# A change to a kernel

A Trainium2 kernel in raw Bass. Each change is traced through the code before it is run; then its result is given, and at the end why.

## The reference

~~~python
import numpy as np
import jax
import jax.numpy as jnp
def _softmax(x, axis=-1):
    return jax.nn.softmax(x, axis=axis)
def _gelu(x):
    return jax.nn.gelu(x, approximate=True)
def _silu(x):
    return jax.nn.silu(x)
def _sigmoid(x):
    return jax.nn.sigmoid(x)
def _layernorm(x, axis=-1, eps=1e-05):
    m = jnp.mean(x, axis=axis, keepdims=True)
    v = jnp.var(x, axis=axis, keepdims=True)
    return (x - m) / jnp.sqrt(v + eps)
def _scatter_add(tgt, idx, src, axis=0):
    return tgt.at[idx].add(src)
def _segment_sum(src, seg, n):
    return jax.ops.segment_sum(src, seg, n)
kernel_name = 'mk_prb_d1_jaxref_r8_ecffe5'
def setup_inputs(seed: int=0):
    np.random.seed(seed)
    _w = jnp.asarray
    def _L0_attn_setup():
        import jax, jax.numpy as jnp
        import numpy as np
        NEG = 10000.0
        key = jax.random.key(seed)
        ks = jax.random.split(key, 5)
        B, S, D = (2, 256, 128)
        std = 1.0 / np.sqrt(D)
        return {'x': jax.random.normal(ks[0], (B, S, D), dtype=jnp.float32), 'Wq': jax.random.normal(ks[1], (D, D), dtype=jnp.float32) * std, 'bq': jnp.zeros((D,), jnp.float32), 'Wk': jax.random.normal(ks[2], (D, D), dtype=jnp.float32) * std, 'bk': jnp.zeros((D,), jnp.float32), 'Wv': jax.random.normal(ks[3], (D, D), dtype=jnp.float32) * std, 'bv': jnp.zeros((D,), jnp.float32), 'Wo': jax.random.normal(ks[4], (D, D), dtype=jnp.float32) * std, 'bo': jnp.zeros((D,), jnp.float32)}
    _L0_attn_in = _L0_attn_setup()
    def _L0_ffn_setup():
        import jax, jax.numpy as jnp
        import numpy as np
        BLOCK = 16
        _GRID = jnp.array([0.0, 0.5, 1.0, 1.5, 2.0, 3.0, 4.0, 6.0], dtype=jnp.float32)
        _MID = jnp.array([0.25, 0.75, 1.25, 1.75, 2.5, 3.5, 5.0], dtype=jnp.float32)
        def fp4_quant_dequant(x):
            shape = x.shape
            xb = x.reshape(shape[:-1] + (shape[-1] // BLOCK, BLOCK))
            scale = jnp.max(jnp.abs(xb), axis=-1, keepdims=True) / 6.0
            scale = jnp.maximum(scale, jnp.float32(1e-12))
            xn = xb / scale
            idx = jnp.searchsorted(_MID, jnp.abs(xn))
            q = _GRID[idx] * jnp.sign(xn) * scale
            return q.reshape(shape)
        def fp4_linear(x, w):
            xq = fp4_quant_dequant(x)
            wq = fp4_quant_dequant(w)
            return jnp.einsum('bsk,nk->bsn', xq, wq)
        key = jax.random.key(seed)
        k1, k2, k3, k4 = jax.random.split(key, 4)
        H, I = (128, 352)
        x = jax.random.normal(k1, (4, 512, H), dtype=jnp.float32)
        w_gate = jax.random.normal(k2, (I, H), dtype=jnp.float32) * 0.02
        w_up = jax.random.normal(k3, (I, H), dtype=jnp.float32) * 0.02
        w_down = jax.random.normal(k4, (H, I), dtype=jnp.float32) * 0.02
        return {'x': x, 'w_gate': w_gate, 'w_up': w_up, 'w_down': w_down}
    _L0_ffn_in = _L0_ffn_setup()
    _d = {'L0_attn_x': _L0_attn_in['x'], 'L0_attn_Wq': _L0_attn_in['Wq'], 'L0_attn_bq': _L0_attn_in['bq'], 'L0_attn_Wk': _L0_attn_in['Wk'], 'L0_attn_bk': _L0_attn_in['bk'], 'L0_attn_Wv': _L0_attn_in['Wv'], 'L0_attn_bv': _L0_attn_in['bv'], 'L0_attn_Wo': _L0_attn_in['Wo'], 'L0_attn_bo': _L0_attn_in['bo'], 'L0_ffn_w_gate': _L0_ffn_in['w_gate'], 'L0_ffn_w_up': _L0_ffn_in['w_up'], 'L0_ffn_w_down': _L0_ffn_in['w_down']}
    _x0 = _d['L0_attn_x']
    _d['L0_attn_x'] = jax.random.normal(jax.random.fold_in(jax.random.key(seed), 1), (2, 1024, 128), dtype=_x0.dtype)
    del _x0
    return _d
def reference(L0_attn_x, L0_attn_Wq, L0_attn_bq, L0_attn_Wk, L0_attn_bk, L0_attn_Wv, L0_attn_bv, L0_attn_Wo, L0_attn_bo, L0_ffn_w_gate, L0_ffn_w_up, L0_ffn_w_down):
    def _L0_attn_ref(x, Wq, bq, Wk, bk, Wv, bv, Wo, bo):
        import jax, jax.numpy as jnp
        import numpy as np
        NEG = 10000.0
        q = jax.nn.relu(x @ Wq + bq)
        k = jax.nn.relu(x @ Wk + bk)
        v = jax.nn.relu(x @ Wv + bv)
        D = q.shape[-1]
        e = jnp.einsum('bqd,bkd->bqk', q, k) / jnp.sqrt(jnp.float32(D))
        S = e.shape[-1]
        causal = (jnp.arange(S)[None, :] > jnp.arange(S)[:, None]).astype(e.dtype)
        e = e - NEG * causal[None, :, :]
        e = jnp.exp(e - jnp.max(e, axis=-1, keepdims=True))
        attn = e / jnp.sum(e, axis=-1, keepdims=True)
        y = jnp.einsum('bqk,bkd->bqd', attn, v)
        return jax.nn.relu(y @ Wo + bo)
    def _L0_ffn_ref(x, w_gate, w_up, w_down):
        import jax, jax.numpy as jnp
        import numpy as np
        BLOCK = 16
        _GRID = jnp.array([0.0, 0.5, 1.0, 1.5, 2.0, 3.0, 4.0, 6.0], dtype=jnp.float32)
        _MID = jnp.array([0.25, 0.75, 1.25, 1.75, 2.5, 3.5, 5.0], dtype=jnp.float32)
        def fp4_quant_dequant(x):
            shape = x.shape
            xb = x.reshape(shape[:-1] + (shape[-1] // BLOCK, BLOCK))
            scale = jnp.max(jnp.abs(xb), axis=-1, keepdims=True) / 6.0
            scale = jnp.maximum(scale, jnp.float32(1e-12))
            xn = xb / scale
            idx = jnp.searchsorted(_MID, jnp.abs(xn))
            q = _GRID[idx] * jnp.sign(xn) * scale
            return q.reshape(shape)
        def fp4_linear(x, w):
            xq = fp4_quant_dequant(x)
            wq = fp4_quant_dequant(w)
            return jnp.einsum('bsk,nk->bsn', xq, wq)
        gate = fp4_linear(x, w_gate)
        y = fp4_linear(x, w_up)
        h = jax.nn.silu(gate) * y
        return fp4_linear(h, w_down)
    x = L0_attn_x
    xn = _layernorm(x, axis=-1)
    x = x + _L0_attn_ref(xn, L0_attn_Wq, L0_attn_bq, L0_attn_Wk, L0_attn_bk, L0_attn_Wv, L0_attn_bv, L0_attn_Wo, L0_attn_bo) + _L0_ffn_ref(xn, L0_ffn_w_gate, L0_ffn_w_up, L0_ffn_w_down)
    return x
_drawn_inputs = setup_inputs
def setup_inputs(seed=0):
    import zlib
    import numpy as np
    out = dict(_drawn_inputs(seed))
    spreads = {'L0_attn_bq': (0.0, 0.8),
     'L0_attn_bk': (0.0, 0.8),
     'L0_attn_bv': (0.0, 0.478),
     'L0_attn_bo': (0.0, 0.285)}
    factors = {'L0_attn_Wq': 3.824,
     'L0_attn_Wk': 3.247,
     'L0_ffn_w_gate': 5.767,
     'L0_ffn_w_up': 5.491,
     'L0_ffn_w_down': 5.509}
    for name, (base, spread) in spreads.items():
        noise = np.random.default_rng([zlib.crc32(name.encode()), seed]).standard_normal(out[name].shape)
        drawn = base * np.exp(spread * noise) if base else spread * noise
        out[name] = jnp.asarray(drawn.astype(out[name].dtype))
    for name, factor in factors.items():
        out[name] = (out[name] * factor).astype(out[name].dtype)
    return out
~~~

## The kernel

This version passes the check below. Parts that the changes do not touch are left out, as marked.

~~~python
from contextlib import ExitStack
import concourse.bass as bass
from concourse import mybir
ALU = mybir.AluOpType
ACT = mybir.ActivationFunctionType
AX = mybir.AxisListType
F32 = mybir.dt.float32
F32R = mybir.dt.float32r
BF16 = mybir.dt.bfloat16
I32 = mybir.dt.int32
P = 128
BLOCK = 16
PER_CHUNK = 4
CHUNK = PER_CHUNK * P
LN_EPS = 1e-5
SCALE_FLOOR = 1e-12
TIE = 1.0 + 2.0 ** -21
SHIFT = 2.0 ** 22
LEAST = 1.5 * 2.0 ** 22
NEG_HIGH, NEG_LOW = -9984.0, -16.0
RSQRT_MAGIC = 1597463007.0
def layer_kernel(nc, x, wq, bq, wk, bk, wv, bv, wo, bo, w_gate, w_up, w_down, out):
    batches, seq, d = x.shape
    inner = w_gate.shape[0]
    tiles = batches * seq // P
    per_batch = seq // P
    chunks = tiles // PER_CHUNK
# ... lines 28 to 35 left out
    out_rows = out.rearrange("b s d -> (b s) d").rearrange("(t p) d -> p t d", p=P)
    order = [0, 1, 2, 3, 4, 7, 6, 8, 5, 9, 15, 10, 14, 11, 13, 12]
    steps = tiles + 3
    qkv_of_step = {0: [("xnT", 1), ("qT", 1)], 1: [("kT", 1), ("vT", 1)], 2: [("v", 1)],
                   3: [("xnT", 2), ("qT", 2)], 4: [("kT", 2), ("vT", 2)], 5: [("v", 2), ("xnT", 3)],
                   6: [("qT", 3), ("kT", 3)], 7: [("vT", 3)], 8: [("v", 3)]}
    low_of_step = {1: ("q", 1), 2: ("k", 1), 4: ("q", 2), 5: ("k", 2), 7: ("q", 3), 8: ("k", 3)}
    layer_norm_of_step = {1: 2, 4: 3}
    quantised_from_step = {1: 0, 2: 3, 3: 7}
    assert tiles == 16 and per_batch == 8 and sorted(order) == list(range(tiles))
    def keys_of(p):
        return order[p] % per_batch + 1
    def halves(p):
        return -(-keys_of(p) // 4)
    def quantised_chunk(i, part):
        return next((c for c, first in quantised_from_step.items() if first + part == i), None)
    fills = [(k, 0) for k in ("xnT", "qT", "kT", "vT", "v", "wgT", "wuT", "xqT")]
    for i in range(steps):
        if 1 <= i <= tiles:
            fills += [(f"pT{h}", i - 1) for h in range(halves(i - 1))]
# ... lines 56 to 69 left out
    with ExitStack() as ctx:
        def sb(name, shape, dt=F32):
            return ctx.enter_context(nc.sbuf_tensor(name, shape, dt))
        def sem(name):
            return ctx.enter_context(nc.semaphore(name))
        x_sb = sb("x_sb", [P, tiles, d])
        wq_sb, wk_sb, wv_sb, wo_sb = (sb(n, [P, d]) for n in ("wq_sb", "wk_sb", "wv_sb", "wo_sb"))
        bq_col, bk_col, bv_col, bq_scaled = (sb(n, [P, 1]) for n in ("bq_col", "bk_col", "bv_col", "bq_scaled"))
        bo_all = sb("bo_all", [P, d])
# ... lines 79 to 84 left out
        xq_high, xq_low = sb("xq_high", [P, tiles * P], F32R), sb("xq_low", [P, tiles * P], F32R)
# ... lines 86 to 92 left out
        mean_var = sb("mean_var", [P, tiles, 2])
        neg_mean = sb("neg_mean", [P, tiles])
        var_eps = sb("var_eps", [P, tiles])
        rstd = sb("rstd", [P, 2, tiles])
        newton = sb("newton", [P, 2, tiles])
# ... lines 98 to 101 left out
        xq_T = sb("xq_T", [P, 2, CHUNK])
        x_stat = sb("x_stat", [P, chunks, 4, blocks_x])
        q_T = sb("q_T", [P, tiles * P])
        k_T = sb("k_T", [P, tiles * P])
        v_T = sb("v_T", [P, CHUNK])
        v_sb = sb("v_sb", [P, tiles * d])
        neg_max = sb("neg_max", [P, tiles])
        row_sum = sb("row_sum", [P, tiles])
# ... lines 110 to 125 left out
        scores = ctx.enter_context(nc.psum_tensor("scores", [P, seq], F32))
        gate = ctx.enter_context(nc.psum_tensor("gate", [P, 512], F32))
        up = ctx.enter_context(nc.psum_tensor("up", [P, 512], F32))
        z_ps = ctx.enter_context(nc.psum_tensor("z_ps", [P, 512], F32))
        shared = [ctx.enter_context(nc.psum_tensor(f"shared{n}", [P, 512], F32)) for n in range(3)]
# ... lines 131 to 133 left out
        x_loaded = [sem(f"x_loaded{c}") for c in range(chunks)]
        ffn_weights_loaded = [sem(f"ffn_weights_loaded{n}") for n in range(3)]
        attn_weights_loaded = sem("attn_weights_loaded")
        bo_loaded = sem("bo_loaded")
        wo_loaded = sem("wo_loaded")
        cleared = sem("cleared")
        rows_cleared = sem("rows_cleared")
# ... lines 141 to 144 left out
        stats_done = sem("stats_done")
        rstd_steps = sem("rstd_steps")
        xn_done = sem("xn_done")
        rstd_done = sem("rstd_done")
# ... lines 149 to 162 left out
            def __init__(self, kind, src, norm, magic, rounded, q, stat, factor):
                self.src, self.norm, self.magic, self.rounded, self.q, self.stat = src, norm, magic, rounded, q, stat
                self.factor = factor
                self.amax_done = sem(f"{kind}_amax_done")
                self.scales_done = sem(f"{kind}_scales_done")
                self.inverse_done = sem(f"{kind}_inverse_done")
                self.normed_done = sem(f"{kind}_normed_done")
                self.magic_done = sem(f"{kind}_magic_done")
                self.sum_done = sem(f"{kind}_sum_done")
                self.rounded_done = sem(f"{kind}_rounded_done")
                self.quantised_done = sem(f"{kind}_quantised_done")
        def by_block(ap):
            return ap.rearrange("p (b j) -> p b j", j=BLOCK)
        def spread(ap, n):
            return ap.rearrange("p (b o) -> p b o", o=1).to_broadcast([P, n, BLOCK])
        wide = [padded, padded, inner]
        w_quant = Quant("w", [w_raw[:, n, :wide[n]] for n in range(3)], [w_norm[:, n, :wide[n]] for n in range(3)],
                        [w_magic[:, n, :wide[n]] for n in range(3)], [w_norm[:, n, :wide[n]] for n in range(3)],
                        [w_q[:, n, :wide[n]] for n in range(3)],
                        [[w_stat[:, n, k, :wide[n] // BLOCK] for k in range(4)] for n in range(3)], 1.0)
        def of_chunk(t):
            return [t[:, c * CHUNK:(c + 1) * CHUNK] for c in range(chunks)]
        x_quant = Quant("x", of_chunk(xn), of_chunk(x_norm), of_chunk(x_magic), of_chunk(x_norm), of_chunk(x_norm),
                        [[x_stat[:, c, k, :] for k in range(4)] for c in range(chunks)], 1.0)
        h_quant = Quant("h", [h_sb[:, i % 2, :] for i in range(tiles)], [h_norm[:, i % 2, :] for i in range(tiles)],
                        [h_magic[:, i % 2, :] for i in range(tiles)], [h_round[:, i % 2, :] for i in range(tiles)],
                        [h_q[:, i % 2, :inner] for i in range(tiles)],
                        [[h_stat[:, i % 2, k, :] for k in range(4)] for i in range(tiles)], 2.0)
        def tile_cols(t, i):
            return t[:, i * P:(i + 1) * P]
        block = ctx.enter_context(nc.Block())
        @block.sync
        def _(sp):
            for c in range(chunks):
                sp.dma_start(x_sb[:, c * PER_CHUNK:(c + 1) * PER_CHUNK, :],
                             x_rows[:, c * PER_CHUNK:(c + 1) * PER_CHUNK, :]).then_inc(x_loaded[c], 16)
                if c == 0:
                    for t, w in ((wq_sb, wq), (wk_sb, wk), (wv_sb, wv)):
                        sp.dma_start(t[:, :], w).then_inc(attn_weights_loaded, 16)
                    for t, b in ((bq_col, bq), (bk_col, bk), (bv_col, bv)):
                        sp.dma_start(t[:, :], b.rearrange("(p o) -> p o", o=1)).then_inc(attn_weights_loaded, 16)
                    sp.dma_start(wo_sb[:, :], wo).then_inc(wo_loaded, 16)
            sp.dma_start(bo_all[:, :], bo.rearrange("(o n) -> o n", o=1).to_broadcast([P, d])).then_inc(bo_loaded, 16)
            for n, t in enumerate(out_order):
                sp.wait_ge(out_done, n + 1)
                sp.dma_start(out_rows[:, t, :], x_ffn[:, t, :]).then_inc(stored, 16)
            sp.wait_ge(stored, 16 * tiles)
        @block.gpsimd
        def _(pool):
            pool.memset(w_q[:, 2, inner:padded], 0.0).then_inc(cleared, 1)
            pool.memset(h_q[:, :, inner:padded], 0.0).then_inc(cleared, 1)
            pool.memset(ident[:, :], 0.0).then_inc(cleared, 1)
            pool.memset(ident_bf[:, :], 0.0).then_inc(cleared, 1)
            pool.memset(mask[:, :, :], 0.0).then_inc(cleared, 1)
            pool.wait_ge(cleared, 5)
            for t in (ident, ident_bf):
                pool.affine_select(out=t[:, :], in_=t[:, :], compare_op=ALU.not_equal, fill=1.0, base=0,
                                   pattern=[[-1, P]], channel_multiplier=1).then_inc(constants_ready, 1)
            for n, value in enumerate((NEG_HIGH, NEG_LOW)):
                pool.affine_select(out=mask[:, n, :], in_=mask[:, n, :], compare_op=ALU.is_ge, fill=value, base=0,
                                   pattern=[[-1, P]], channel_multiplier=1).then_inc(constants_ready, 1)
            def normalise(q, j):
                pool.wait_ge(q.inverse_done, j + 1)
                if q is h_quant and j >= 2:
                    pool.wait_ge(q.rounded_done, j - 1)
                n = q.stat[j][2].shape[1]
                pool.tensor_tensor(by_block(q.norm[j]), by_block(q.src[j]), spread(q.stat[j][2], n),
                                   ALU.mult).then_inc(q.normed_done, 1)
            def dequantise(q, j):
                pool.wait_ge(q.rounded_done, j + 1)
                if q is h_quant and j >= 2:
                    pool.wait_ge(bank_filled, place[("hT", j - 2)] + 1)
                n = q.stat[j][3].shape[1]
                pool.tensor_tensor(by_block(q.q[j]), by_block(q.rounded[j]), spread(q.stat[j][3], n),
                                   ALU.mult).then_inc(q.quantised_done, 1)
            def add_ffn(i):
                pool.wait_ge(bank_copied, place[("down", i)] + 1)
                pool.tensor_tensor(x_ffn[:, i, :], ffn_sb[:, i % 2, :], x_sb[:, i, :],
                                   ALU.add).then_inc(xffn_done, 1)
            def layer_norm(c):
                pool.wait_ge(rstd_done, 1)
                for t in range(c * PER_CHUNK, (c + 1) * PER_CHUNK):
                    pool.tensor_scalar(tile_cols(xn, t), x_sb[:, t, :], neg_mean[:, t:t + 1], rstd[:, 1, t:t + 1],
                                       ALU.add, ALU.mult).then_inc(xn_done, 1)
            def low_part(low, full, high, key, done):
                pool.wait_ge(bank_copied, place[key] + 1)
                pool.tensor_tensor(low, full, high.bitcast(F32), ALU.subtract).then_inc(done, 1)
            def low_weights(n, key):
                low_part(w_low[:, n, :], w_T[:, n, :], w_high[:, n, :], (key, 0), w_low_done)
            def low_xq(c):
                cols = slice(c * CHUNK, (c + 1) * CHUNK)
                low_part(xq_low[:, cols], xq_T[:, c % 2, :], xq_high[:, cols], ("xqT", c), xq_low_done)
            def low_qk(which, c):
                cols = slice(c * CHUNK, (c + 1) * CHUNK)
                if which == "q":
                    low_part(q_low[:, cols], q_T[:, cols], q_high[:, cols], ("qT", c), qk_low_done)
                else:
                    low_part(k_low[:, cols], k_T[:, cols], k_high[:, cols], ("kT", c), qk_low_done)
# ... lines 261 to 263 left out
            dequantise(w_quant, 0)
            dequantise(w_quant, 1)
            dequantise(x_quant, 0)
            low_qk("q", 0)
            low_qk("k", 0)
            low_weights(0, "wgT")
            low_weights(1, "wuT")
            layer_norm(1)
            low_xq(0)
            normalise(w_quant, 2)
            for i in range(steps):
                if 1 <= i <= tiles:
                    dequantise(h_quant, i - 1)
# ... lines 277 to 293 left out
        def _(act):
# ... lines 295 to 299 left out
            act.dma_start(w_raw[:, 2, 0:inner], w_down).then_inc(ffn_weights_loaded[2], 16)
            def empty(key, dst, src=slice(0, CHUNK), func=ACT.Copy, high=None, **kw):
                n = place[key]
                act.wait_ge(bank_filled, n + 1)
                if high is not None:
                    act.activation(high, shared[n % 3][:, src], func, **kw)
                act.activation(dst, shared[n % 3][:, src], func, **kw).then_inc(bank_copied, 1)
            def magic(q, j):
                act.wait_ge(q.normed_done, j + 1)
                if q is h_quant and j >= 2:
                    act.wait_ge(q.rounded_done, j - 1)
                act.activation(q.magic[j], q.norm[j], ACT.Abs, scale=SHIFT).then_inc(q.magic_done, 1)
            def empty_qkv(kind, c):
                cols = slice(c * CHUNK, (c + 1) * CHUNK)
                if kind == "xnT":
                    empty(("xnT", c), xn_T[:, c % 2, :])
                if kind == "qT":
                    empty(("qT", c), q_T[:, cols], func=ACT.Relu, high=q_high[:, cols], bias=bq_scaled[:, :],
                          scale=e_scale)
                if kind == "kT":
                    empty(("kT", c), k_T[:, cols], func=ACT.Relu, high=k_high[:, cols], bias=bk_col[:, :])
                if kind == "vT":
                    empty(("vT", c), v_T[:, :], func=ACT.Relu, bias=bv_col[:, :])
                if kind == "v":
                    empty(("v", c), v_sb[:, cols])
            act.wait_ge(attn_weights_loaded, 16 * 6)
            act.activation(bq_scaled[:, :], bq_col[:, :], ACT.Copy, scale=e_scale).then_inc(bias_scaled, 1)
            act.wait_ge(bias_scaled, 1)
            empty_qkv("xnT", 0)
            magic(w_quant, 0)
            magic(w_quant, 1)
            empty_qkv("qT", 0)
            magic(x_quant, 0)
            empty_qkv("kT", 0)
            empty_qkv("vT", 0)
            empty_qkv("v", 0)
            empty(("wgT", 0), w_T[:, 0, :], slice(0, padded), high=w_high[:, 0, :])
            empty(("wuT", 0), w_T[:, 1, :], slice(0, padded), high=w_high[:, 1, :])
            empty(("xqT", 0), xq_T[:, 0, :], high=xq_high[:, 0:CHUNK])
            for i in range(steps):
                if 1 <= i <= tiles:
                    p = i - 1
                    if p >= 2:
                        act.wait_ge(bank_filled, place[("yT", p - 2)] + 1)
                    for h in range(halves(p)):
                        width = min(keys_of(p) * P - h * 512, 512)
                        empty((f"pT{h}", p), p_T[:, p % 2, h * 512:h * 512 + width], slice(0, width))
                if 3 <= i <= tiles + 2:
                    j = i - 3
                    if j >= 2:
                        act.wait_ge(xffn_done, j - 1)
                    empty(("down", j), ffn_sb[:, j % 2, :], slice(0, P))
                if i < tiles:
                    width = keys_of(i) * P
                    act.wait_ge(max_done, i + 1)
                    if i >= 2:
                        act.wait_ge(bank_filled, place[(f"pT{halves(i - 2) - 1}", i - 2)] + 1)
                    act.activation(p_sb[:, i % 2, :width], scores[:, :width], ACT.Exp, bias=neg_max[:, i:i + 1],
                                   scale=1.0, accum_out=row_sum[:, i:i + 1]).then_inc(exp_done, 1)
                    act.wait_ge(gate_up_done, i + 1)
                    if i >= 2:
                        act.wait_ge(gated_done, i - 1)
# ... lines 362 to 373 left out
                if 1 <= i <= tiles:
                    p = i - 1
                    if p >= 2:
                        act.wait_ge(z_done, p - 1)
                    empty(("yT", p), y_T[:, p % 2, :], slice(0, P))
                if i == 1:
# ... lines 380 to 382 left out
                if quantised_chunk(i, 3) is not None:
                    c = quantised_chunk(i, 3)
                    cols = slice(c * CHUNK, (c + 1) * CHUNK)
                    if c >= 2:
                        act.wait_ge(xq_low_done, c - 1)
                    empty(("xqT", c), xq_T[:, c % 2, :], high=xq_high[:, cols])
        @block.vector
        def _(dve):
            def block_max(q, j):
                dve.tensor_reduce(q.stat[j][0], by_block(q.src[j]), AX.X, ALU.max,
                                  apply_absolute_value=True).then_inc(q.amax_done, 1)
            def layer_stats(first, last):
                for c in range(first // PER_CHUNK, last // PER_CHUNK):
                    dve.wait_ge(x_loaded[c], 16)
                    for t in range(c * PER_CHUNK, (c + 1) * PER_CHUNK):
                        dve.bn_stats(stats[:, t, :], x_sb[:, t, :]).then_inc(stats_done, 1)
                for t in range(first, last):
                    dve.wait_ge(stats_done, last + first if first == 0 else 2 * first + (last - first))
                    dve.bn_aggr(mean_var[:, t, :], stats[:, t, :]).then_inc(stats_done, 1)
                dve.wait_ge(stats_done, 2 * last)
                base = 0 if first == 0 else 12
                cols = slice(first, last)
                v, half = var_eps[:, cols], newton[:, 0, cols]
                count = [base]
                def then(ins, fill=None):
                    count[0] += 1
                    ins.then_inc(rstd_steps, 1)
                    if fill is not None and first == 0:
                        dve.wait_ge(ffn_weights_loaded[fill], 32 if fill < 2 else 16)
                        block_max(w_quant, fill)
                    dve.wait_ge(rstd_steps, count[0])
                then(dve.tensor_scalar(v, mean_var[:, cols, 1], LN_EPS, None, ALU.add))
                then(dve.tensor_scalar(half.bitcast(I32), v.bitcast(I32), 1, None, ALU.logical_shift_right))
                then(dve.tensor_scalar(rstd[:, 0, cols].bitcast(I32), half.bitcast(I32), -1.0, RSQRT_MAGIC,
                                       ALU.mult, ALU.add))
                for k in range(3):
                    y, new = rstd[:, k % 2, cols], rstd[:, (k + 1) % 2, cols]
                    then(dve.tensor_tensor(newton[:, 0, cols], y, y, ALU.mult), fill=k)
                    then(dve.scalar_tensor_tensor(newton[:, 1, cols], newton[:, 0, cols], -0.5, v, ALU.mult, ALU.mult))
                    then(dve.scalar_tensor_tensor(new, newton[:, 1, cols], 1.5, y, ALU.add, ALU.mult))
                if first > 0:
                    dve.tensor_scalar(neg_mean[:, cols], mean_var[:, cols, 0], -1.0, None,
                                      ALU.mult).then_inc(rstd_done, 1)
            def layer_norm(c):
                for t in range(c * PER_CHUNK, (c + 1) * PER_CHUNK):
                    dve.tensor_scalar(tile_cols(xn, t), x_sb[:, t, :], mean_var[:, t, 0:1], rstd[:, 1, t:t + 1],
                                      ALU.subtract, ALU.mult).then_inc(xn_done, 1)
            def block_scales(q, j):
                amax, larger, inverse, negative = q.stat[j]
                f = q.factor
                dve.wait_ge(q.amax_done, j + 1)
                dve.tensor_scalar(larger, amax, TIE / 6.0, TIE * SCALE_FLOOR * f, ALU.mult,
                                  ALU.max).then_inc(q.scales_done, 1)
                if q is h_quant and j >= 2:
                    dve.wait_ge(q.quantised_done, j - 1)
                dve.tensor_scalar(negative, amax, -1.0 / (6.0 * f), -SCALE_FLOOR, ALU.mult,
                                  ALU.min).then_inc(q.scales_done, 1)
            def block_inverse(q, j):
                dve.wait_ge(q.scales_done, 2 * j + 1)
                dve.reciprocal(q.stat[j][2], q.stat[j][1]).then_inc(q.inverse_done, 1)
            def add_magic(q, j):
                dve.wait_ge(q.magic_done, j + 1)
                if q is h_quant and j >= 2:
                    dve.wait_ge(q.quantised_done, j - 1)
                dve.scalar_tensor_tensor(q.rounded[j], q.magic[j], LEAST, q.norm[j], ALU.max,
                                         ALU.add).then_inc(q.sum_done, 1)
            def take_magic(q, j):
                dve.wait_ge(q.sum_done, j + 1)
                dve.scalar_tensor_tensor(q.rounded[j], q.magic[j], LEAST, q.rounded[j], ALU.max,
                                         ALU.subtract).then_inc(q.rounded_done, 1)
            dve.memset(w_raw[last_part:P, 0:2, (k_parts - 1) * P:padded], 0.0).then_inc(rows_cleared, 1)
            dve.wait_ge(rows_cleared, 1)
            layer_stats(0, PER_CHUNK)
            layer_norm(0)
            block_scales(w_quant, 0)
            block_scales(w_quant, 1)
            block_inverse(w_quant, 0)
            block_inverse(w_quant, 1)
            dve.wait_ge(xn_done, PER_CHUNK)
            block_max(x_quant, 0)
            block_scales(x_quant, 0)
            block_scales(w_quant, 2)
            block_inverse(x_quant, 0)
            block_inverse(w_quant, 2)
            add_magic(w_quant, 0)
            add_magic(w_quant, 1)
            take_magic(w_quant, 0)
            take_magic(w_quant, 1)
            add_magic(x_quant, 0)
            take_magic(x_quant, 0)
            layer_stats(PER_CHUNK, tiles)
            for i in range(steps):
                if 2 <= i <= tiles + 1:
                    p = i - 2
# ... lines 477 to 481 left out
                if 2 <= i <= tiles + 1:
                    dve.wait_ge(sum_inverted, p + 1)
                    dve.wait_ge(z_done, p + 1)
                    if p == 0:
                        dve.wait_ge(bo_loaded, 16)
                    dve.scalar_tensor_tensor(z_sb[:, order[p], :], z_ps[:, :d], row_inv[:, p:p + 1], bo_all[:, :],
                                             ALU.mult, ALU.add).then_inc(z_scaled, 1)
                for t in outs_of_step[i]:
                    dve.wait_ge(z_scaled, order.index(t) + 1)
                    dve.wait_ge(xffn_done, t + 1)
                    dve.scalar_tensor_tensor(x_ffn[:, t, :], z_sb[:, t, :], 0.0, x_ffn[:, t, :],
# ... lines 493 to 530 left out
        def _(pe):
            def bank(key):
                n = place[key]
                if n >= 3:
                    pe.wait_ge(bank_copied, n - 2)
                return shared[n % 3]
            def copied(key):
                pe.wait_ge(bank_copied, place[key] + 1)
            def transposes(key, src, parts):
                out_bank = bank(key)
                for k in range(parts):
                    last = pe.transpose(out_bank[:, k * P:(k + 1) * P], src[:, k * P:(k + 1) * P], ident[:, :])
                last.then_inc(bank_filled, 1)
            def split_product(dst, a, a_high, a_low, b, b_high, b_low, split, stop):
                if not split:
                    return pe.matmul(dst, a, b, start=True, stop=stop)
                pe.matmul(dst, a_low, b_high, start=True, stop=False)
                pe.matmul(dst, a_high, b_low, start=False, stop=False)
                return pe.matmul(dst, a_high, b_high, start=False, stop=stop)
            def fill_qkv(kind, c):
                cols = slice(c * CHUNK, (c + 1) * CHUNK)
                if kind == "xnT":
                    pe.wait_ge(xn_done, (c + 1) * PER_CHUNK)
                    transposes(("xnT", c), xn[:, cols], PER_CHUNK)
                elif kind == "v":
                    copied(("vT", c))
                    transposes(("v", c), v_T, PER_CHUNK)
                else:
                    if kind == "qT" and c == 0:
                        pe.wait_ge(attn_weights_loaded, 16 * 6)
                    if kind == "qT":
                        copied(("xnT", c))
                    w = {"qT": wq_sb, "kT": wk_sb, "vT": wv_sb}[kind]
                    pe.matmul(bank((kind, c))[:, :], w[:, :], xn_T[:, c % 2, :], start=True,
                              stop=True).then_inc(bank_filled, 1)
            def fill_xq(c):
                pe.wait_ge(x_quant.quantised_done, c + 1)
                transposes(("xqT", c), x_norm[:, c * CHUNK:(c + 1) * CHUNK], PER_CHUNK)
            pe.wait_ge(constants_ready, 4)
            def fill_weights(key, n):
                pe.wait_ge(w_quant.quantised_done, n + 1)
                transposes((key, 0), w_q[:, n, :], k_parts)
            for kind in ("xnT", "qT", "kT", "vT", "v"):
                fill_qkv(kind, 0)
            fill_weights("wgT", 0)
            fill_weights("wuT", 1)
            fill_xq(0)
            for i in range(steps):
                if 1 <= i <= tiles:
                    p = i - 1
                    pe.wait_ge(exp_done, p + 1)
                    for h in range(halves(p)):
                        transposes((f"pT{h}", p), p_sb[:, p % 2, h * 512:(h + 1) * 512], min(keys_of(p) - 4 * h, 4))
                if 2 <= i <= tiles + 1:
                    p = i - 2
                    copied(("yT", p))
                    if p == 0:
                        pe.wait_ge(wo_loaded, 16)
                    if p >= 1:
                        pe.wait_ge(z_scaled, p)
                    pe.matmul(z_ps[:, :d], y_T[:, p % 2, :], wo_sb[:, :], start=True, stop=True).then_inc(z_done, 1)
                if 3 <= i <= tiles + 2:
                    j = i - 3
# ... lines 594 to 596 left out
                    for k in range(k_parts):
                        rows = P if k < k_parts - 1 else last_part
                        mm = pe.matmul(down_bank[:, :d], h_T[:rows, j % 2, k * P:(k + 1) * P],
                                       w_T[:rows, 2, k * P:(k + 1) * P], start=(k == 0), stop=(k == k_parts - 1))
                    mm.then_inc(bank_filled, 1)
                if i < tiles:
                    t, width = order[i], keys_of(i) * P
                    copied(("kT", t // PER_CHUNK))
                    if width > P:
                        pe.wait_ge(qk_low_done, 2 * (t // PER_CHUNK + 1))
                    if i >= 1:
                        pe.wait_ge(exp_done, i)
                    for h in range(halves(i)):
                        end = min(width, (h + 1) * 512)
                        first_key = t // per_batch * seq
                        keys = slice(first_key + h * 512, first_key + end)
                        split_product(scores[:, h * 512:end], tile_cols(q_T, t), tile_cols(q_high, t),
                                      tile_cols(q_low, t), k_T[:, keys], k_high[:, keys], k_low[:, keys],
                                      end - h * 512 >= 2 * P, h < halves(i) - 1)
                    diagonal = scores[:, width - P:width]
                    pe.matmul(diagonal, ident_bf[:, :], mask[:, 0, :], start=False, stop=False)
                    pe.matmul(diagonal, ident_bf[:, :], mask[:, 1, :], start=False, stop=True).then_inc(scores_done, 1)
                    copied(("wuT", 0))
                    copied(("xqT", i // PER_CHUNK))
                    if i >= 1:
                        pe.wait_ge(h_done, i)
                    split = i not in (0, PER_CHUNK)
                    if split:
                        pe.wait_ge(w_low_done, 2)
                        pe.wait_ge(xq_low_done, i // PER_CHUNK + 1)
                    for n, dst in enumerate((gate, up)):
                        mm = split_product(dst[:, :inner], xq_T[:, i // PER_CHUNK % 2, :P], tile_cols(xq_high, i),
                                           tile_cols(xq_low, i), w_T[:, n, :inner], w_high[:, n, :inner],
                                           w_low[:, n, :inner], split, True)
                    mm.then_inc(gate_up_done, 1)
                if 2 <= i <= tiles + 1:
                    j = i - 2
                    pe.wait_ge(h_quant.quantised_done, j + 1)
                    transposes(("hT", j), h_q[:, j % 2, :], k_parts)
                if 1 <= i <= tiles:
# ... lines 637 to 640 left out
                    for k in range(keys_of(p)):
                        mm = pe.matmul(y_bank[:, :P], tile_cols(v_sb, order[p] // per_batch * per_batch + k),
                                       p_T[:, p % 2, k * P:(k + 1) * P], start=(k == 0), stop=(k == keys_of(p) - 1))
                    mm.then_inc(bank_filled, 1)
                if i == 1:
                    fill_weights("wdT", 2)
# ... lines 647 to 650 left out
_INS = ['L0_attn_x', 'L0_attn_Wq', 'L0_attn_bq', 'L0_attn_Wk', 'L0_attn_bk', 'L0_attn_Wv', 'L0_attn_bv',
        'L0_attn_Wo', 'L0_attn_bo', 'L0_ffn_w_gate', 'L0_ffn_w_up', 'L0_ffn_w_down']
def kernel(**inputs):
# ... lines 654 to 659 left out
    for name in _INS:
        a = _np.ascontiguousarray(inputs[name])
        arrays[f"in_{name}_dram"] = a
        args.append(nc.dram_tensor(f"in_{name}_dram", a.shape, _mybir.dt.from_np(a.dtype), kind="ExternalInput").ap())
    x = inputs['L0_attn_x']
    args.append(nc.dram_tensor("out_0_dram", tuple(x.shape), _mybir.dt.from_np(_np.dtype('float32')),
# ... lines 666 to 670 left out
~~~

## The check

Each version is built for the chip and then run in the instruction-level simulator with its race detector on. The run must end, and the outputs must be finite and agree with the reference within bounds. A version can fail by a data race, a semaphore race, a deadlock, NaN or inf, wrong values, a read of memory that it has not written, or a refusal by the build. The simulator fills memory that was never written with NaN and refuses most reads of bytes that still belong to an earlier tile. The race detector takes semaphore waits and drains, with what follows from them, as order. Queue order serves between TensorE's matmuls and transposes, except in the row-tile case below; on another engine it does not order a compute instruction's write after an earlier compute instruction's read, whatever the distance. It also counts as data races, when nothing orders them, two engines on one PSUM bank and 32-partition quadrant, reads included; two matmuls from different row tiles of one tiling mode into one bank and quadrant; and two Pool instructions in which different Q7 cores both read or both write the same 16 partitions, the cores being counted from each operand's start partition. A wait on an engine's compute instruction covers its earlier compute instructions. Most reads of SBUF or PSUM bytes last written under another tensor's name are refused, padding included.

## Change 1, to the kernel above

~~~diff
--- before.py
+++ after.py
@@ -36,11 +36,10 @@
     out_rows = out.rearrange("b s d -> (b s) d").rearrange("(t p) d -> p t d", p=P)
     order = [0, 1, 2, 3, 4, 7, 6, 8, 5, 9, 15, 10, 14, 11, 13, 12]
     steps = tiles + 3
-    qkv_of_step = {0: [("xnT", 1), ("qT", 1)], 1: [("kT", 1), ("vT", 1)], 2: [("v", 1)],
-                   3: [("xnT", 2), ("qT", 2)], 4: [("kT", 2), ("vT", 2)], 5: [("v", 2), ("xnT", 3)],
-                   6: [("qT", 3), ("kT", 3)], 7: [("vT", 3)], 8: [("v", 3)]}
-    low_of_step = {1: ("q", 1), 2: ("k", 1), 4: ("q", 2), 5: ("k", 2), 7: ("q", 3), 8: ("k", 3)}
-    layer_norm_of_step = {1: 2, 4: 3}
+    qkv_of_step = {1: [("xnT", 2)], 2: [("qT", 2)], 3: [("kT", 2), ("vT", 2)], 4: [("v", 2)],
+                   5: [("xnT", 3)], 6: [("qT", 3), ("kT", 3)], 7: [("vT", 3)], 8: [("v", 3)]}
+    low_of_step = {0: ("k", 0), 1: ("q", 1), 2: ("k", 1), 4: ("q", 2), 5: ("k", 2), 7: ("q", 3), 8: ("k", 3)}
+    layer_norm_of_step = {3: 3}
     quantised_from_step = {1: 0, 2: 3, 3: 7}
     assert tiles == 16 and per_batch == 8 and sorted(order) == list(range(tiles))
     def keys_of(p):
@@ -49,7 +48,9 @@
         return -(-keys_of(p) // 4)
     def quantised_chunk(i, part):
         return next((c for c, first in quantised_from_step.items() if first + part == i), None)
-    fills = [(k, 0) for k in ("xnT", "qT", "kT", "vT", "v", "wgT", "wuT", "xqT")]
+    first_fills = [("xnT", 0), ("qT", 0), ("kT", 0), ("xnT", 1), ("vT", 0), ("qT", 1), ("v", 0), ("kT", 1),
+                   ("wgT", 0), ("vT", 1), ("wuT", 0), ("v", 1), ("xqT", 0)]
+    fills = list(first_fills)
     for i in range(steps):
         if 1 <= i <= tiles:
             fills += [(f"pT{h}", i - 1) for h in range(halves(i - 1))]
@@ -103,7 +104,7 @@
         x_stat = sb("x_stat", [P, chunks, 4, blocks_x])
         q_T = sb("q_T", [P, tiles * P])
         k_T = sb("k_T", [P, tiles * P])
-        v_T = sb("v_T", [P, CHUNK])
+        v_T = sb("v_T", [P, 2, CHUNK])
         v_sb = sb("v_sb", [P, tiles * d])
         neg_max = sb("neg_max", [P, tiles])
         row_sum = sb("row_sum", [P, tiles])
@@ -264,13 +265,12 @@
             dequantise(w_quant, 0)
             dequantise(w_quant, 1)
             dequantise(x_quant, 0)
-            low_qk("q", 0)
-            low_qk("k", 0)
+            normalise(w_quant, 2)
+            layer_norm(2)
             low_weights(0, "wgT")
             low_weights(1, "wuT")
-            layer_norm(1)
             low_xq(0)
-            normalise(w_quant, 2)
+            low_qk("q", 0)
             for i in range(steps):
                 if 1 <= i <= tiles:
                     dequantise(h_quant, i - 1)
@@ -319,7 +319,7 @@
                 if kind == "kT":
                     empty(("kT", c), k_T[:, cols], func=ACT.Relu, high=k_high[:, cols], bias=bk_col[:, :])
                 if kind == "vT":
-                    empty(("vT", c), v_T[:, :], func=ACT.Relu, bias=bv_col[:, :])
+                    empty(("vT", c), v_T[:, c % 2, :], func=ACT.Relu, bias=bv_col[:, :])
                 if kind == "v":
                     empty(("v", c), v_sb[:, cols])
             act.wait_ge(attn_weights_loaded, 16 * 6)
@@ -329,12 +329,17 @@
             magic(w_quant, 0)
             magic(w_quant, 1)
             empty_qkv("qT", 0)
+            empty_qkv("kT", 0)
             magic(x_quant, 0)
-            empty_qkv("kT", 0)
+            empty_qkv("xnT", 1)
             empty_qkv("vT", 0)
+            empty_qkv("qT", 1)
             empty_qkv("v", 0)
+            empty_qkv("kT", 1)
             empty(("wgT", 0), w_T[:, 0, :], slice(0, padded), high=w_high[:, 0, :])
+            empty_qkv("vT", 1)
             empty(("wuT", 0), w_T[:, 1, :], slice(0, padded), high=w_high[:, 1, :])
+            empty_qkv("v", 1)
             empty(("xqT", 0), xq_T[:, 0, :], high=xq_high[:, 0:CHUNK])
             for i in range(steps):
                 if 1 <= i <= tiles:
@@ -391,38 +396,36 @@
             def block_max(q, j):
                 dve.tensor_reduce(q.stat[j][0], by_block(q.src[j]), AX.X, ALU.max,
                                   apply_absolute_value=True).then_inc(q.amax_done, 1)
-            def layer_stats(first, last):
+            stats_count = [0, 0]
+            def layer_stats(first, last, between=()):
+                between = list(between)
                 for c in range(first // PER_CHUNK, last // PER_CHUNK):
                     dve.wait_ge(x_loaded[c], 16)
                     for t in range(c * PER_CHUNK, (c + 1) * PER_CHUNK):
                         dve.bn_stats(stats[:, t, :], x_sb[:, t, :]).then_inc(stats_done, 1)
+                stats_count[0] += last - first
+                dve.wait_ge(stats_done, stats_count[0])
                 for t in range(first, last):
-                    dve.wait_ge(stats_done, last + first if first == 0 else 2 * first + (last - first))
                     dve.bn_aggr(mean_var[:, t, :], stats[:, t, :]).then_inc(stats_done, 1)
-                dve.wait_ge(stats_done, 2 * last)
-                base = 0 if first == 0 else 12
+                stats_count[0] += last - first
+                dve.wait_ge(stats_done, stats_count[0])
                 cols = slice(first, last)
                 v, half = var_eps[:, cols], newton[:, 0, cols]
-                count = [base]
-                def then(ins, fill=None):
-                    count[0] += 1
+                def then(ins):
+                    stats_count[1] += 1
                     ins.then_inc(rstd_steps, 1)
-                    if fill is not None and first == 0:
-                        dve.wait_ge(ffn_weights_loaded[fill], 32 if fill < 2 else 16)
-                        block_max(w_quant, fill)
-                    dve.wait_ge(rstd_steps, count[0])
+                    if between:
+                        between.pop(0)()
+                    dve.wait_ge(rstd_steps, stats_count[1])
                 then(dve.tensor_scalar(v, mean_var[:, cols, 1], LN_EPS, None, ALU.add))
                 then(dve.tensor_scalar(half.bitcast(I32), v.bitcast(I32), 1, None, ALU.logical_shift_right))
                 then(dve.tensor_scalar(rstd[:, 0, cols].bitcast(I32), half.bitcast(I32), -1.0, RSQRT_MAGIC,
                                        ALU.mult, ALU.add))
                 for k in range(3):
                     y, new = rstd[:, k % 2, cols], rstd[:, (k + 1) % 2, cols]
-                    then(dve.tensor_tensor(newton[:, 0, cols], y, y, ALU.mult), fill=k)
+                    then(dve.tensor_tensor(newton[:, 0, cols], y, y, ALU.mult))
                     then(dve.scalar_tensor_tensor(newton[:, 1, cols], newton[:, 0, cols], -0.5, v, ALU.mult, ALU.mult))
                     then(dve.scalar_tensor_tensor(new, newton[:, 1, cols], 1.5, y, ALU.add, ALU.mult))
-                if first > 0:
-                    dve.tensor_scalar(neg_mean[:, cols], mean_var[:, cols, 0], -1.0, None,
-                                      ALU.mult).then_inc(rstd_done, 1)
             def layer_norm(c):
                 for t in range(c * PER_CHUNK, (c + 1) * PER_CHUNK):
                     dve.tensor_scalar(tile_cols(xn, t), x_sb[:, t, :], mean_var[:, t, 0:1], rstd[:, 1, t:t + 1],
@@ -452,7 +455,10 @@
                                          ALU.subtract).then_inc(q.rounded_done, 1)
             dve.memset(w_raw[last_part:P, 0:2, (k_parts - 1) * P:padded], 0.0).then_inc(rows_cleared, 1)
             dve.wait_ge(rows_cleared, 1)
-            layer_stats(0, PER_CHUNK)
+            def weight_max(n):
+                dve.wait_ge(ffn_weights_loaded[n], 32 if n < 2 else 16)
+                block_max(w_quant, n)
+            layer_stats(0, PER_CHUNK, [lambda: weight_max(0), lambda: weight_max(1), lambda: weight_max(2)])
             layer_norm(0)
             block_scales(w_quant, 0)
             block_scales(w_quant, 1)
@@ -460,17 +466,19 @@
             block_inverse(w_quant, 1)
             dve.wait_ge(xn_done, PER_CHUNK)
             block_max(x_quant, 0)
+            block_scales(w_quant, 2)
             block_scales(x_quant, 0)
-            block_scales(w_quant, 2)
+            block_inverse(w_quant, 2)
             block_inverse(x_quant, 0)
-            block_inverse(w_quant, 2)
-            add_magic(w_quant, 0)
-            add_magic(w_quant, 1)
-            take_magic(w_quant, 0)
-            take_magic(w_quant, 1)
+            layer_stats(PER_CHUNK, 2 * PER_CHUNK,
+                        [lambda: add_magic(w_quant, 0), lambda: add_magic(w_quant, 1),
+                         lambda: take_magic(w_quant, 0), lambda: take_magic(w_quant, 1)])
+            layer_norm(1)
             add_magic(x_quant, 0)
             take_magic(x_quant, 0)
-            layer_stats(PER_CHUNK, tiles)
+            layer_stats(2 * PER_CHUNK, tiles)
+            dve.tensor_scalar(neg_mean[:, 2 * PER_CHUNK:], mean_var[:, 2 * PER_CHUNK:, 0], -1.0, None,
+                              ALU.mult).then_inc(rstd_done, 1)
             for i in range(steps):
                 if 2 <= i <= tiles + 1:
                     p = i - 2
@@ -554,7 +562,7 @@
                     transposes(("xnT", c), xn[:, cols], PER_CHUNK)
                 elif kind == "v":
                     copied(("vT", c))
-                    transposes(("v", c), v_T, PER_CHUNK)
+                    transposes(("v", c), v_T[:, c % 2, :], PER_CHUNK)
                 else:
                     if kind == "qT" and c == 0:
                         pe.wait_ge(attn_weights_loaded, 16 * 6)
@@ -570,11 +578,13 @@
             def fill_weights(key, n):
                 pe.wait_ge(w_quant.quantised_done, n + 1)
                 transposes((key, 0), w_q[:, n, :], k_parts)
-            for kind in ("xnT", "qT", "kT", "vT", "v"):
-                fill_qkv(kind, 0)
-            fill_weights("wgT", 0)
-            fill_weights("wuT", 1)
-            fill_xq(0)
+            for kind, c in first_fills:
+                if kind == "xqT":
+                    fill_xq(c)
+                elif kind in ("wgT", "wuT"):
+                    fill_weights(kind, ("wgT", "wuT").index(kind))
+                else:
+                    fill_qkv(kind, c)
             for i in range(steps):
                 if 1 <= i <= tiles:
                     p = i - 1
@@ -602,7 +612,7 @@
                 if i < tiles:
                     t, width = order[i], keys_of(i) * P
                     copied(("kT", t // PER_CHUNK))
-                    if width > P:
+                    if i >= 2:
                         pe.wait_ge(qk_low_done, 2 * (t // PER_CHUNK + 1))
                     if i >= 1:
                         pe.wait_ge(exp_done, i)
@@ -612,7 +622,7 @@
                         keys = slice(first_key + h * 512, first_key + end)
                         split_product(scores[:, h * 512:end], tile_cols(q_T, t), tile_cols(q_high, t),
                                       tile_cols(q_low, t), k_T[:, keys], k_high[:, keys], k_low[:, keys],
-                                      end - h * 512 >= 2 * P, h < halves(i) - 1)
+                                      i >= 2 and end - h * 512 >= 2 * P, h < halves(i) - 1)
                     diagonal = scores[:, width - P:width]
                     pe.matmul(diagonal, ident_bf[:, :], mask[:, 0, :], start=False, stop=False)
                     pe.matmul(diagonal, ident_bf[:, :], mask[:, 1, :], start=False, stop=True).then_inc(scores_done, 1)
@@ -620,7 +630,7 @@
                     copied(("xqT", i // PER_CHUNK))
                     if i >= 1:
                         pe.wait_ge(h_done, i)
-                    split = i not in (0, PER_CHUNK)
+                    split = i not in (0, 1, PER_CHUNK)
                     if split:
                         pe.wait_ge(w_low_done, 2)
                         pe.wait_ge(xq_low_done, i // PER_CHUNK + 1)
~~~

### Trace

1. Hunks in order.
 - `qkv_of_step` loses step 0 and shifts the chunk 1 and 2 entries. `low_of_step` gains `0: ("k", 0)`. `layer_norm_of_step` becomes `{3: 3}`. Semaphores touched: `bank_filled`, `bank_copied`, `qk_low_done`, `xn_done`.
 - `first_fills` has 13 keys, feeding `place` and the three `shared` banks.
 - `v_T` becomes `[P, 2, CHUNK]`, 2 KiB more per partition.
 - Pool prologue: `normalise(w_quant, 2)` and `layer_norm(2)` move up, `layer_norm(1)` goes, `low_qk("k", 0)` leaves for step 0.
 - ACT: `vT` writes `v_T[:, c % 2, :]`, and chunk 1 copies are interleaved.
 - DVE: `layer_stats` gets running counters and `between`, and is called three times. `layer_norm(1)` is now on DVE. `neg_mean` is written once for columns 8 to 15.
 - PE: `v` reads `v_T[:, c % 2, :]`. The prologue loops over `first_fills`. The `qk_low_done` wait and the scores split start at `i >= 2`. The gate/up split excludes `i` in (0, 1, 4).

2. Do the ACT copies follow the fill order? Fills: xnT0=0, qT0=1, kT0=2, xnT1=3, vT0=4, qT1=5, v0=6, kT1=7, wgT=8, vT1=9, wuT=10, v1=11, xqT0=12. ACT has xnT0, qT0, kT0, (magic x), xnT1, vT0, qT1, v0, kT1, wgT, vT1, wuT, v1, xqT. These are identical. PE fill 3 waits `bank_copied >= 1`, fill 7 waits 5, fill 12 waits 10: each covers the copy of fill n-3 in the same bank. The in-loop list building is left out; step keys were already sparse (no step 9 and up), so a missing step 0 is not a new kind of lookup.

3. Are `xn_T` and `v_T` reused too early? vT0 (n=4) reads `xn_T[:, 0]`, copied at count 1, and its bank wait is 2. qT1 waits `copied(("xnT", 1))`, count 4; kT1 and vT1 follow on PE. The next writer of `xn_T[:, 0]` is the xnT2 copy at step 1. It waits for xnT2's `bank_filled`, which covers PE's earlier reads by vT0. v0 waits count 5 (vT0 copied), v1 waits count 10. The vT1 copy goes to the other half of `v_T`, so it does not meet v0's read. vT2 writes half 0 after its own fill, later on PE than v0. The slice `v_T[:, c % 2, :]` is two-dimensional with 512 columns, which `transposes` slices by 128. Ordered.

4. Can Pool's increments of `xn_done` meet the chunk 1 wait? PE waits 8 for xnT1. DVE gives 4 in `layer_norm(0)` and 4 in `layer_norm(1)`. Pool's `layer_norm(2)` first waits `rstd_done >= 1`. That increment comes from the `neg_mean` instruction, which stands after `layer_norm(1)` on DVE; a wait on it covers the earlier ones. So Pool supplies only 9 to 16, and xnT2's 12 and xnT3's 16 (step 5, after Pool's step 3) are met properly.

5. Are the DVE counters right? `stats_done`: 4, 8; then 12, 16; then 24, 32. `rstd_steps`: 12, 24, 36, each step waiting its own number after any inserted callable. Three Newton rounds end in `rstd[:, 1, ...]` (k=2 writes index 1), which `layer_norm(1)` reads after the wait at 24. `mean_var` columns 4 to 7 are covered by the wait at 16. `neg_mean` covers columns 8 to 15, and Pool normalises only chunks 2 and 3 now. No unwritten column is read.

6. Quantiser counts: `weight_max` runs 0, 1, 2, so `amax_done` is 3. `block_scales` for w runs 0, 1, 2, giving `scales_done` 2, 4, 6, against waits 1, 3, 5. Inverses run in order 0, 1, 2. Pool's `normalise(w_quant, 2)` waits 3. In the second `layer_stats`, `add_magic` 0 and 1 and then `take_magic` 0 and 1 wait `magic_done` 1, 2 and `sum_done` 1, 2. These counts match their jobs.

7. Is there a cycle? DVE's second `layer_stats` needs ACT's magic for w0 and w1, which follow only the xnT0 copy and Pool's normalise. The Pool lines just before `dequantise(w_quant, 0)` are left out. ACT's kT0 copy before `magic(x_quant, 0)` needs fill 2, which has no bank wait. ACT's xnT1 copy needs DVE's `layer_norm(1)`, ahead of `add_magic(x_quant, 0)` on DVE. Pool's `dequantise(x_quant, 0)` waits for `take_magic(x_quant, 0)`. `layer_norm(2)` waits for chunks 2 and 3 to load, no more. `low_weights` waits for counts 9 and 11, which PE and ACT reach with chunk 1 and the dequantised weights. No loop closes.

8. Low parts of q and k: Pool's order is q0, k0 (step 0), q1, k1, and so on. PE at i=2 (t=2) waits 2; at i=4 (t=4) it waits 4, met by Pool's steps 1 and 2. At i=10 (t=15) it waits 8, met at Pool's step 8. At i=0 and i=1 the scores use `tile_cols(q_T, t)` and `k_T[:, keys]` in full fp32, with `start=True`, and neither low tensor is read. The tile index is kept there, so scores at i=1 are those of tile 1.

9. Does the gate/up product keep its tile index without the split at i=1? `split = i not in (0, 1, PER_CHUNK)` is False. `split_product` then returns `pe.matmul(dst, a, b, start=True, stop=stop)`, using only `a`. The call passes `a = xq_T[:, i // PER_CHUNK % 2, :P]`.
 - i=0: `xq_T[:, 0, 0:128]`, tile 0 of chunk 0. Right.
 - i=4: `xq_T[:, 1, 0:128]`, tile 4. Right.
 - i=1: 1 // 4 % 2 = 0, so `xq_T[:, 0, 0:128]` again. That is tile 0; tile 1 lies in columns 128 to 255.
 - i=2: split, with `tile_cols(xq_high, 2)` and the low part, columns 256 to 383. Right.
 The fixed `:P` served only the first tile of a chunk. The split branch took the tile from `tile_cols(xq_high, i)`, which i=1 now bypasses.

10. Does anything repair it later? gate and up for i=1 feed `h_sb[:, 1, :]`, hT, the down product and `add_ffn(1)`, which writes `x_ffn[:, 1, :]` from `ffn_sb` plus `x_sb[:, 1, :]`. Thus rows 128 to 255 of batch 0 receive the FFN result of rows 0 to 127. The inputs are random and the FFN weights are scaled up by more than 5, so these rows are unrelated and the FFN term is not negligible. The bytes read are finite and written, and `copied(("xqT", 0))` orders the read, so no race or NaN arises from it.

11. Space: `v_T` grows by 2048 bytes per partition. Many allocations (lines 79 to 84, 86 to 92, 98 to 101, 110 to 125 of the kernel) are left out, so the total cannot be formed. The large visible tensors make it a modest risk of a build refusal. PSUM is unchanged.

12. Weighing: bank order, counters and buffer halves all hold. The fault of step 9 is certain on every schedule: tile 1's gate and up are computed from tile 0's activations. The run should end with finite outputs, with 128 rows disagreeing with the reference. The forecast is wrong values, with the unseen space total the only rival.

Verdict before the run: it gives wrong values (chance of passing: 3 in 100).

### Result

The version gave wrong values.

~~~text
output 0 (2, 1024, 128): relative error 4.116e-01 (under 2e-2 is asked for); farthest at (0, 172, 40): -6.5884270668029785 for 13.57934856414795
~~~

## Trying a fix

Step 9 of the trace found this fault. The farthest element, (0, 172, 40), lies in rows 128 to 255 of batch 0, which is tile 1; -6.588 for 13.579 fits its FFN term taken from tile 0. The operand needs columns of tile `i % PER_CHUNK`.

~~~diff
--- before.py
+++ after.py
@@ -636,5 +636,6 @@
                         pe.wait_ge(xq_low_done, i // PER_CHUNK + 1)
                     for n, dst in enumerate((gate, up)):
-                        mm = split_product(dst[:, :inner], xq_T[:, i // PER_CHUNK % 2, :P], tile_cols(xq_high, i),
+                        mm = split_product(dst[:, :inner], tile_cols(xq_T[:, i // PER_CHUNK % 2, :], i % PER_CHUNK),
+                                           tile_cols(xq_high, i),
                                            tile_cols(xq_low, i), w_T[:, n, :inner], w_high[:, n, :inner],
                                            w_low[:, n, :inner], split, True)
~~~

At i=1 the full operand becomes columns 128 to 255 of `xq_T[:, 0, :]`, tile 1; at i=0 and i=4 it stays columns 0 to 127. The read is ordered by `copied(("xqT", 0))`, and the next copy into that half comes after a later bank fill on the PE queue. No count or space changes. The first run ended with finite outputs, so only a smaller error hidden by this one remains as a risk. Chance of passing: 95 in 100.

The patched version passed the check.

The run confirms that naming tile 1's columns at i=1 restores the values; the patched version was not run on a chip. The patch cures the fault and adds no wait; it gives up no overlap and no part of the change, since i=1 stays unsplit. It shows no other place to mend. The forecast's "comes after a later bank fill on the PE queue" guesses at left-out lines of the PE loop for where that fill stands.

## Why change 1 failed

The rule is the indexing in the code. With `split` false, `split_product` uses only its operands `a` and `b`, so `a` itself must name the tile in every step that takes that branch.

In the kernel before the change `:P` was safe, because the unsplit steps were 0 and `PER_CHUNK`, each first in its chunk. All other steps took `tile_cols(xq_high, i)`.

A chip executing these operands would be harmed too, since the wrong columns are named in the instruction; that is not run.

The trace in hindsight. The trace's forecast was right. Step 9 decided it by evaluating the slice at i=1, and step 10 named the rows.
Step 1 is false in "shifts the chunk 1 and 2 entries": the chunk 1 entries leave `qkv_of_step` altogether and go to `first_fills`; chunk 2's are moved.
Step 7 is false in "which follow only the xnT0 copy and Pool's normalise": ACT also first waits `attn_weights_loaded` at 96 and `bias_scaled` at 1. Neither closes a cycle. Step 7 is also false in "`layer_norm(2)` waits for chunks 2 and 3 to load, no more": it waits `rstd_done >= 1`, as step 4 says, and that comes from DVE's `neg_mean` instruction, after `take_magic(x_quant, 0)` and the whole third `layer_stats`. This closes no cycle either, since Pool's `dequantise(x_quant, 0)` already waits for that `take_magic`.
Steps 2, 7, 8 and 11 rest partly on left-out lines. The failing version's finished run settles step 11's space doubt and step 7's deadlock doubt. The patched version passed, so no second fault showed.

To carry over. When a change adds an index to a special-case branch, evaluate every operand that only that branch uses at the new index, since a fixed slice such as `:P` may have been right only for the old members.
